# A change to a kernel

A Trainium2 kernel in raw Bass. Each change is traced through the code before it is run; then its result is given, and at the end why.

## The inputs

From the reference program:

~~~python
kernel_name = 'mk_perceiver_d2_seqx_r4_0a54f1'
~~~

The reference program's inputs, by name, type and shape:

~~~text
x: float32 [2, 256, 256]
ctx_1024: float32 [2, 4096, 256]
mask_BxS2_bk1: bool [2, 4096]
L0_xattn_Wq: float32 [256, 256]
L0_xattn_Wk: float32 [256, 256]
L0_xattn_Wv: float32 [256, 256]
L0_xattn_Wo: float32 [256, 256]
L0_attn_W_qkv: float32 [256, 768]
L0_attn_u_qkv: float32 [768]
L0_attn_sigma_qkv: float32 [1]
L0_attn_W_proj: float32 [256, 256]
L0_attn_u_proj: float32 [256]
L0_attn_sigma_proj: float32 [1]
L0_ffn_P_w: float32 [64, 256]
L0_ffn_U1: float32 [12, 64]
L0_ffn_U2: float32 [12, 64]
L0_ffn_U3: float32 [12, 64]
L0_ffn_W1: float32 [12, 256, 256]
L0_ffn_W2: float32 [12, 256, 256]
L0_ffn_b2: float32 [12, 256]
L1_xattn_Wq: float32 [256, 1024]
L1_xattn_bq: float32 [1024]
L1_xattn_Wk: float32 [256, 1024]
L1_xattn_bk: float32 [1024]
L1_xattn_Wv: float32 [256, 1024]
L1_xattn_bv: float32 [1024]
L1_xattn_Wo: float32 [1024, 256]
L1_xattn_bo: float32 [256]
L1_xattn_ln_gamma: float32 [256]
L1_xattn_ln_beta: float32 [256]
L1_attn_Wq: float32 [256, 256]
L1_attn_Wk: float32 [256, 256]
L1_attn_Wv: float32 [256, 256]
L1_attn_Wo: float32 [256, 256]
L1_ffn_w_gate: float32 [768, 256]
L1_ffn_w_up: float32 [768, 256]
L1_ffn_w_down: float32 [256, 768]
~~~

## The kernel

This version passes the check below. Parts that the changes do not touch are left out, as marked.

~~~python
import concourse.bass as bass
from concourse import mybir
from contextlib import ExitStack
F32 = mybir.dt.float32
F16 = mybir.dt.float16
BF16 = mybir.dt.bfloat16
U8 = mybir.dt.uint8
ALU = mybir.AluOpType
ACT = mybir.ActivationFunctionType
AX = mybir.AxisListType
P = 128
B = 2
SQ = 256
# ... lines 14 to 43 left out
    def sb(self, name, shape, dt, scope=None):
        return (scope or self.ctx).enter_context(self.nc.sbuf_tensor(name, shape, dt))
    def sem(self, name):
        self.sems.append(self.sem_scope.enter_context(self.nc.semaphore(name)))
        return self.sems[-1]
# ... lines 49 to 70 left out
    loaded, made = chip.sem("x_loaded"), chip.sem("const_made")
# ... lines 72 to 86 left out
def layer_norm(chip, tag, after=()):
    nc = chip.nc
    with ExitStack() as scope:
# ... lines 90 to 95 left out
        with nc.Block() as block:
# ... lines 97 to 101 left out
            def _(dve):
# ... lines 103 to 108 left out
                dve.tensor_scalar(ve[:], mv[:, :, 1], 1e-5, None, ALU.add).then_inc(var, 1)
                dve.wait_ge(rstd, 1)
                for t in range(NT):
                    dve.tensor_scalar(chip.xn[:, t, :], chip.x[:, t, :], mv[:, t, 0:1], rs[:, t:t + 1],
                                      ALU.subtract, ALU.mult).then_inc(xn_done, 1)
# ... lines 114 to 135 left out
        self.loaded = chip.sem(f"{tag}_pld")
# ... lines 137 to 156 left out
def project_context(chip, context, mask, mask_out, scratch, beside):
# ... lines 158 to 167 left out
    NTILE = len(tiles)
    NB = 4
# ... lines 170 to 172 left out
    with ExitStack() as scope:
# ... lines 174 to 192 left out
        def halves(j, n):
            l, kind, m, s = tiles[n]
            bank = chip.banks[(j * NTILE + n) % NB]
# ... lines 196 to 201 left out
        with nc.Block() as block:
# ... lines 203 to 240 left out
            def _(pe):
                with pe.Fori(0, PAIRS) as it:
                    for j in range(2):
                        pe.wait_ge(c_lo, it * 2 + (j + 1))
                        for n, (l, kind, m, s) in enumerate(tiles):
                            if j == 0 and (n == 0 or tiles[n - 1][:2] != (l, kind)):
                                pe.wait_ge(w_lo, 2 * l + (2 if kind == "v" else 1))
                            pe.wait_ge(lo_done, tile_no(it, j, n + 1))
                            bank = chip.banks[(j * NTILE + n) % NB]
# ... lines 250 to 292 left out
            def _(dve):
# ... lines 294 to 301 left out
                dve.tensor_scalar(m16[:], m8[:], 60000.0, -60000.0, ALU.mult, ALU.add).then_inc(mask_made, 1)
                def step(it, j, last):
                    for n, (l, kind, m, s) in enumerate(tiles):
# ... lines 305 to 309 left out
                        if l == 1 and kind == "k":
                            dve.scalar_tensor_tensor(out=lo, in0=src, scalar=bk[:, m:m + 1], in1=hi,
                                                     op0=ALU.add, op1=ALU.subtract).then_inc(lo_done, 1)
# ... lines 313 to 319 left out
def project_queries(chip, tag, weight, bias_q, hd, q_dram, early=None):
    nc = chip.nc
    MT = NH * hd // P
    with ExitStack() as scope:
# ... lines 324 to 327 left out
        loaded, ready, hi, lo, out = (chip.sem(f"{tag}_{n}") for n in ("ld", "rdy", "hi", "lo", "out"))
        with nc.Block() as block:
            @block.sync
            def _(sp):
# ... lines 332 to 335 left out
                qd = q_dram.rearrange("h (m p) t -> h p m t", p=P)
                sp.wait_ge(hi, MT)
                sp.dma_start(qd[0], qh[:]).then_inc(out, 16)
                sp.wait_ge(lo, MT)
                sp.dma_start(qd[1], ql[:]).then_inc(out, 16)
# ... lines 341 to 362 left out
            def _(dve):
                for m in range(MT):
# ... lines 365 to 367 left out
                    else:
                        dve.scalar_tensor_tensor(out=ql[:, m, :], in0=chip.banks[m % 4], scalar=bq[:, m:m + 1],
                                                 in1=qh[:, m, :], op0=ALU.add, op1=ALU.subtract).then_inc(lo, 1)
class CrossBuffers:
    def __init__(self, chip, tag, hd, scope, q_dram, k_dram, v_dram):
        self.hd, self.q_dram, self.k_dram, self.v_dram = hd, q_dram, k_dram, v_dram
# ... lines 374 to 377 left out
        else:
            self.k1 = [chip.sb(f"{tag}_k1{w}", [P, SK], F16, scope) for w in range(4)]
            self.k2 = [chip.sb(f"{tag}_k2{w}", [KR, SK], F16, scope) for w in range(4)]
            self.q1 = [chip.sb(f"{tag}_q1{w}", [P, SQ], F16, scope) for w in range(4)]
        self.qa = [chip.sb(f"{tag}_qa{w}", [KR, SQ], F16, scope) for w in range(4)]
        self.qb = [chip.sb(f"{tag}_qb{w}", [KR, SQ], F16, scope) for w in range(4)]
        self.v = [chip.sb(f"{tag}_v{w}", [P, SK // P, 1 + 2 * hd], F16, scope) for w in range(4)]
        self.loaded = [chip.sem(f"{tag}_ld{w}") for w in range(4)]
        self.rows_in = [chip.sem(f"{tag}_rows{w}") for w in range(4)]
    def load_keys_values(self, eng, it, w):
        b, j, hd = w // 2, w % 2, self.hd
# ... lines 389 to 393 left out
        for buf, at, half in places:
# ... lines 395 to 397 left out
    def load_queries(self, eng, it, w):
        b, j, hd = w // 2, w % 2, self.hd
        toks, head = slice(b * SQ, (b + 1) * SQ), bass.ds(it * (2 * hd) + j * hd, hd)
        if hd == 16:
            places = ((self.qa[w], 0, 0), (self.qa[w], 16, 0), (self.qa[w], 32, 1))
        else:
            places = ((self.q1[w], 0, 0), (self.q1[w], 64, 0), (self.qa[w], 0, 1))
        for buf, at, half in places:
            eng.dma_start(buf[at:at + hd, :], self.q_dram[half, head, toks]).then_inc(self.loaded[w], 16)
class SmallCrossBuffers:
    def __init__(self, chip, tag, scope, q_dram, k_dram, v_dram):
        self.q_dram, self.k_dram, self.v_dram = q_dram, k_dram, v_dram
        self.k = [chip.sb(f"{tag}_k{w}", [P, SK // 2], F16, scope) for w in range(4)]
        self.qa = [chip.sb(f"{tag}_qa{w}", [P, SQ], F16, scope) for w in range(4)]
        self.qb = [chip.sb(f"{tag}_qb{w}", [P, SQ], F16, scope) for w in range(4)]
        self.v = [chip.sb(f"{tag}_v{w}", [P, SK // P, 33], F16, scope) for w in range(4)]
        self.vf = [chip.sb(f"{tag}_vf{w}", [P, SK // P, 32], F32, scope) for w in range(4)]
        self.loaded = [chip.sem(f"{tag}_ld{w}") for w in range(4)]
        self.rows_in = [chip.sem(f"{tag}_rows{w}") for w in range(4)]
    def load_rows(self, eng, w, mask_rows, key_rows, q_rows):
        b, half = w // 2, SK // 2
        for h in range(2):
            ks = slice(h * half, (h + 1) * half)
            eng.dma_start(self.k[w][64 * h + 48:64 * h + 49, :], mask_rows[b:b + 1, ks]).then_inc(self.rows_in[w], 16)
            eng.dma_start(self.k[w][64 * h + 49:64 * h + 51, :], key_rows[:, ks]).then_inc(self.rows_in[w], 16)
            eng.dma_start(self.qa[w][64 * h + 48:64 * h + 64, :], q_rows).then_inc(self.rows_in[w], 16)
    def load(self, eng, it, w):
        b, j, half = w // 2, w % 2, SK // 2
        head = bass.ds(it * 32 + j * 16, 16)
        for h in range(2):
            ks = slice(b * SK + h * half, b * SK + (h + 1) * half)
            for at, part in ((0, 0), (16, 1), (32, 0)):
                eng.dma_start(self.k[w][64 * h + at:64 * h + at + 16, :], self.k_dram[part, head, ks]).then_inc(self.loaded[w], 16)
            toks = slice(b * SQ, (b + 1) * SQ)
            for at, part in ((0, 0), (16, 0), (32, 1)):
                eng.dma_start(self.qa[w][64 * h + at:64 * h + at + 16, :], self.q_dram[part, head, toks]).then_inc(self.loaded[w], 16)
        vd = self.v_dram[bass.ds(it * 2 + j, 1), :, b * (SK // P):(b + 1) * (SK // P), :]
        eng.dma_start(self.v[w][:], vd.rearrange("h p c e -> p (h c) e")).then_inc(self.loaded[w], 16)
def cross_attention_small(chip, tag, buffers, att, mask_rows, key_rows, q_rows, fold, after=()):
    nc = chip.nc
    GR, GK, W, VL, NP = 8, 4, 4, 3, 8
    PAIRS = NH // 2
    UNITS = PAIRS * W
# ... lines 441 to 446 stand in the diff
        kbuf, qa, qb, v, vf, loaded, rows_in = (buffers.k, buffers.qa, buffers.qb, buffers.v, buffers.vf,
                                                buffers.loaded, buffers.rows_in)
        prob = [chip.sb(f"{tag}_p{i}", [P, GK, SQ], F32, scope) for i in range(NP)]
        mx = [chip.sb(f"{tag}_mx{i}", [P, 2, GR], F32, scope) for i in range(2)]
        nm = [chip.sb(f"{tag}_nm{i}", [P, 2], F32, scope) for i in range(2)]
# ... lines 452 to 467 stand in the diff
        def ahead(u, n):
            it, w = u[0], u[1] + n
            while w >= W:
                it, w = it + 1, w - W
            while w < 0:
                it, w = it - 1, w + W
            if isinstance(it, int) and not 0 <= it < PAIRS:
                return None
            return it, w
        def body_work(u, g):
            place = [2 * g, 2 * g + 1, 2 * g + 2][0 if g < 4 else 1 if g < 6 else 2]
            pair = (ahead(u, 1), 6 + g) if g < 2 else (ahead(u, 2), g - 2)
            work = [(place + h, "c", pair[0], 2 * pair[1] + h) for h in range(2)]
            if g == 4:
                work.insert(0, (8, "t", ahead(u, 1), 0))
            if g == 5:
                work.append((13, "x", ahead(u, -1), 0))
            return [a for a in work if a[2] is not None]
        def bank(place):
            return abank[place % 3]
        def chunks_before(u, place):
            return nth(u, 16, 28 + (place if place < 8 else place - 1 if place < 13 else place - 2))
        def wait_free(eng, u, place):
            p, b = place - 3, u
            while True:
                if p < 0:
                    p, b = p + USES, (b[0], b[1] - 1)
                if isinstance(b[0], int) and b[0] * W + b[1] < -2:
                    return
                kinds = {at: kind for g in range(GR) for at, kind, _a, _n in body_work(b, g)}
# ... lines 498 to 500 left out
            if kinds[p] == "t":
                eng.wait_ge(qb_done, nth(b, 1, 2))
            elif kinds[p] == "x":
                eng.wait_ge(x_done, nth(b, 1, 0))
            else:
                eng.wait_ge(chunk_done, chunks_before(b, p) + 1)
# ... lines 507 to 516 left out
        def real(u):
            return not (isinstance(u[0], int) and u[0] * W + u[1] < 0)
        def is_first(u):
            return isinstance(u[0], int) and u[0] * W + u[1] == 0
        with nc.Block() as block:
            @block.sync
            def _(sp):
# ... lines 524 to 530 left out
                with sp.Fori(0, PAIRS - 1) as it:
                    for w in range(W):
                        hold(sp, pv_done, nth((it, w), GR, GR), passed)
# ... lines 534 to 536 left out
            def _(pe):
                def scores(u, g):
                    w = u[1]
                    if g == 0:
                        pe.wait_ge(qb_done, nth(u, 1, 1))
                    if not (is_first(u) and g < 2):
                        pe.wait_ge(p_ready, nth(u, GR, g - 1))
                    for j in range(2):
                        for h in range(2):
                            r, c = slice(64 * h, 64 * h + 64), 2 * h + j
                            last = pe.matmul(chip.s_ps[g % 2][:, c * SQ:(c + 1) * SQ], kbuf[w][r, (2 * g + j) * P:(2 * g + j + 1) * P],
                                             qb[w][r, :], start=True, stop=True)
                    last.then_inc(s_ready, 1)
                def chunk(u, place, a, n):
                    w, qt, c, h = a[1], n // 8, n // 2 % 4, n % 2
                    if n == 0:
# ... lines 553 to 558 stand in the diff
                def negated_maxima(u, place, a):
                    pe.wait_ge(mcol_done, nth(a, 2, 2))
                    out, i = bank(place), a[1] % 2
                    pe.matmul(out[:, 0:SQ], ident[:], qa[a[1]][:], start=True, stop=False, skip_group_check=True)
                    for qt in range(2):
                        last = pe.matmul(out[:, qt * P:(qt + 1) * P], mcol[i][:, qt].rearrange("p a c -> p (a c)"), ident[:],
                                         start=False, stop=(qt == 1), skip_group_check=True)
                    last.then_inc(qb_ready, 1)
                def folded(u, place, a):
                    pe.wait_ge(o_copied, nth(a, 1, 1))
                    for qt in range(2):
                        last = pe.matmul(bank(place)[:, qt * 32:qt * 32 + 32], o_sb[:, qt * P:(qt + 1) * P], fold_sb[:],
                                         start=True, stop=True)
                    last.then_inc(x_ready, 1)
                def values(u, g):
                    w = u[1]
                    if g == 0:
                        if not is_first(u):
                            pe.wait_ge(o_copied, nth(u, 1, 0))
                        pe.wait_ge(vf_done, nth(u, 1, 1))
                    pe.wait_ge(p_ready, nth(u, GR, g + 1))
                    for c in range(GK):
                        kt = 16 * (c // 2) + 2 * g + c % 2
                        last = pe.matmul(o[32 * c:32 * c + 32, 0:SQ], vf[w][:, kt, :], prob[g % NP][:, c, :],
                                         start=(g == 0), stop=(g == GR - 1), skip_group_check=True)
                    last.then_inc(pv_done, 1)
                def body(u):
                    for g in range(GR):
                        if real(u) or (u[1] == -1 and g >= 6):
                            s = u if g + 2 < GR else ahead(u, 1)
                            if s:
                                scores(s, (g + 2) % GR)
                        for place, kind, a, n in body_work(u, g):
                            wait_free(pe, u, place)
                            if kind == "c":
                                chunk(u, place, a, n)
                            elif kind == "t":
                                negated_maxima(u, place, a)
                            else:
                                folded(u, place, a)
                        if real(u):
                            if g >= VL:
                                values(u, g - VL)
                            elif not is_first(u):
                                values((u[0], u[1] - 1) if u[1] else (u[0] - 1, W - 1), GR + g - VL)
                pe.wait_ge(ident_made, 1)
                pe.wait_ge(fold_in, 16)
                all_units(pe, body)
                for g in range(GR - VL, GR):
                    values((PAIRS - 1, W - 1), g)
                pe.wait_ge(x_done, UNITS - 1)
                folded(None, 13, (PAIRS - 1, W - 1))
            @block.scalar
            def _(act):
                def queries(a, place):
                    act.wait_ge(qb_ready, nth(a, 1, 1))
                    act.activation(qb[a[1]][:], bank(place)[:, 0:SQ], ACT.Copy).then_inc(qb_done, 1)
# ... lines 616 to 625 stand in the diff
                        if not is_first(u):
# ... lines 627 to 632 stand in the diff
                            queries(ahead(u, 1), 8)
                all_units(act, body)
                copied((PAIRS - 1, W - 1))
            @block.gpsimd
            def _(pool):
# ... lines 638 to 649 stand in the diff
                    pool.wait_ge(nm_done, nth(a, 1, 1))
                    if not (isinstance(a[0], int) and a[0] * W + a[1] < 2):
                        pool.wait_ge(qb_ready, nth(a, 1, -1))
                    wide = nm[i][:].unsqueeze(2).to_broadcast([P, 2, 2])
                    pool.tensor_tensor(mcol[i][:, :, :, 49], wide, zero[:], ALU.add).then_inc(mcol_done, 1)
                    pool.wait_ge(mcol_done, nth(a, 2, 1))
                    pool.tensor_tensor(mcol[i][:, :, :, 50], wide, mcol[i][:, :, :, 49], ALU.subtract).then_inc(mcol_done, 1)
                def whole_values(a):
# ... lines 658 to 664 stand in the diff
                    whole_values(ahead(u, 1))
                all_units(pool, body)
            @block.vector
            def _(dve):
                for w in (0, 1):
# ... lines 670 to 678 stand in the diff
                    if not (isinstance(a[0], int) and a[0] * W + a[1] < 2):
                        dve.wait_ge(mcol_done, nth(a, 2, -2))
                    dve.tensor_reduce(nm[i][:], mx[i][:], AX.X, ALU.max, negate=True).then_inc(nm_done, 1)
                def output(place, a):
                    i, b, j = a[1] % 2, a[1] // 2, a[1] % 2
                    x = bank(place)[:, 0:64].rearrange("p (t e) -> p t e", e=32)
                    dve.wait_ge(x_ready, nth(a, 1, 1))
                    dve.reciprocal(rd[i][:], x[:, :, hd]).then_inc(rd_done, 1)
                    dve.wait_ge(rd_done, nth(a, 1, 1))
                    out = att[:, 2 * b:2 * b + 2, bass.ds(a[0] * (2 * hd) + j * hd, hd)]
                    dve.tensor_tensor(out, x[:, :, 0:hd], rd[i][:].unsqueeze(2).to_broadcast([P, 2, hd]), ALU.mult).then_inc(x_done, 1)
# ... lines 690 to 696 stand in the diff
                            elif kind == "x":
                                output(place, a)
                all_units(dve, body)
                output(13, (PAIRS - 1, W - 1))
                dve.wait_ge(x_done, UNITS)
def cross_attention(chip, tag, buffers, att, mask_rows=None, key_rows=None, q_rows=None, after=()):
    nc = chip.nc
    hd = buffers.hd
    small = hd == 16
    GR = 8
    GK = SK // P // GR
    NA = 2 * SK // 512
# ... lines 709 to 712 left out
    W = 4
# ... lines 714 to 718 left out
    with ExitStack() as scope:
        qa, qb, v, loaded, rows_in = buffers.qa, buffers.qb, buffers.v, buffers.loaded, buffers.rows_in
        if small:
            kbuf = buffers.k1
        else:
            k1, k2, q1 = buffers.k1, buffers.k2, buffers.q1
        prob = [chip.sb(f"{tag}_p{i}", [P, GK, SQ], F32, scope) for i in range(NP)]
        rest = [chip.sb(f"{tag}_r{i}", [P, GK, SQ], F16, scope) for i in range(NP)]
        mx = [chip.sb(f"{tag}_mx{i}", [P, 2, NA // 2], F32, scope) for i in range(2)]
        nm = [chip.sb(f"{tag}_nm{i}", [P, 2], F32, scope) for i in range(2)]
        nmh = [chip.sb(f"{tag}_nmh{i}", [P, 2], F16, scope) for i in range(2)]
        mcol = [chip.sb(f"{tag}_mcol{i}", [P, 2, P], F32, scope) for i in range(2)]
# ... lines 731 to 737 left out
        NLOAD = 7
        PRESETS = 3 if small else 1
        ROWS = 48 if small else 16
        cleared, passed = chip.sem(f"{tag}_cleared"), chip.sem(f"{tag}_passed")
        SP_, PP_, AP_, OP_ = 2, NP, 2, 8
        NPOOL = len(POOL_GROUPS)
        def k_pass2(w, c):
            ks = slice(c * P, (c + 1) * P)
            if small:
                return [(kbuf[w][:, ks], qb[w][:, :])]
            return [(k1[w][:, ks], q1[w][:, :]), (k2[w][:, ks], qb[w][:, :])]
        def k_pass1(w, qt, c):
            qs, ks = slice(qt * P, (qt + 1) * P), slice(c * 512, (c + 1) * 512)
            if small:
                return qa[w][:, qs], kbuf[w][:, ks]
# ... lines 753 to 757 left out
        def ahead(it, w, n):
            w += n
            if w >= W:
                w, it = w - W, it + 1
                if isinstance(it, int) and it >= PAIRS:
                    return None
            return it, w
# ... lines 765 to 802 left out
        with nc.Block() as block:
            @block.sync
            def _(sp):
                for w in range(W):
                    sp.wait_ge(preset[w], PRESETS)
                    if small:
                        sp.dma_start(kbuf[w][48:49, :], mask_rows[w // 2:w // 2 + 1, :]).then_inc(rows_in[w], 16)
                        sp.dma_start(kbuf[w][49:51, :], key_rows).then_inc(rows_in[w], 16)
# ... lines 811 to 820 left out
            def _(pe):
# ... lines 822 to 832 left out
                def maxima(u, n):
# ... lines 834 to 839 left out
                    else:
                        if n == 0:
                            pe.wait_ge(preset[w], PRESETS)
                            pe.wait_ge(rows_in[w], ROWS)
                            pe.wait_ge(loaded[w], it * (16 * NLOAD) + 16 * NLOAD)
# ... lines 845 to 847 left out
                def values(it, w, g, half):
# ... lines 849 to 852 left out
                    if g in POOL_GROUPS:
                        pe.wait_ge(rest_pool, it * (W * NPOOL) + (w * NPOOL + POOL_GROUPS.index(g) + 1))
                    else:
                        n = len(VECTOR_GROUPS)
                        pe.wait_ge(rest_dve, it * (2 * W * n) + 2 * (w * n + VECTOR_GROUPS.index(g) + 1))
# ... lines 858 to 898 left out
            def _(act):
                for w in range(W):
                    act.wait_ge(preset[w], PRESETS)
                    if small:
                        act.dma_start(qa[w][48:64, :], q_rows).then_inc(rows_in[w], 16)
                    buffers.load_queries(act, 0, w)
                def unit(it, w):
                    for g in range(GR):
                        act.wait_ge(s_ready, group_no(it, w, g) + 1)
                        act.wait_ge(pv_done, group_no(it, w, g) + 1)
                        act.activation(prob[g % NP][:], chip.s_ps[g % 2][:].rearrange("p (c q) -> p c q", q=SQ),
                                       ACT.Exp, scale=hd ** -0.5).then_inc(p_ready, 1)
# ... lines 911 to 916 left out
            def _(pool):
                for i in range(2):
                    pool.memset(mcol[i][:], 0.0).then_inc(cleared, 1)
# ... lines 920 to 928 left out
            def _(dve):
                def maxima(u, n):
                    it, w = u
                    dve.wait_ge(a_ready, a_use(it, w, n) + 1)
                    if n == "t":
                        dve.tensor_tensor(qb[w][0:KR, :], a_bank(it, w, n)[0:KR, 0:SQ], qa[w][0:KR, :], ALU.add).then_inc(a_done, 1)
# ... lines 935 to 937 left out
                    if n == NA - 1:
# ... lines 939 to 941 left out
                        dve.tensor_reduce(nm[i][:], mx[i][:], AX.X, ALU.max, negate=True).then_inc(m_step, 1)
# ... lines 943 to 945 left out
                        dve.tensor_copy(mcol[i][:, :, MC], nmh[i][:]).then_inc(m_step, 1)
                        dve.tensor_tensor(mcol[i][:, :, MC + 1], nm[i][:], nmh[i][:], ALU.subtract).then_inc(m_step, 1)
                def output(it, w):
# ... lines 949 to 954 left out
                    dve.tensor_tensor(ov[i][:], o[:, :, 1:1 + hd], ov[i][:], ALU.add).then_inc(o_step, 1)
# ... lines 956 to 958 left out
                    dve.tensor_tensor(out, ov[i][:], rd[i][:].unsqueeze(2).to_broadcast([P, 2, hd]), ALU.mult).then_inc(o_step, 1)
                def first():
# ... lines 961 to 964 left out
                    else:
                        for w in range(W):
                            dve.memset(qa[w][64:66, :], 0.0).then_inc(preset[w], 1)
# ... lines 968 to 973 left out
                    dve.wait_ge(cleared, 2)
# ... lines 975 to 994 left out
def rows_project(chip, tag, src, dims, weight, finish, bias_in=None, after=()):
# ... lines 996 to 1047 left out
def add_to_x(chip):
    def finish(dve, t, done):
        dve.tensor_tensor(chip.x[:, t, :], chip.banks[t][:, 0:D], chip.x[:, t, :], ALU.add).then_inc(done, 1)
    return finish
class NormRows:
    def __init__(self, chip, scope, bo, gamma, beta):
        self.chip, self.src = chip, (bo, gamma, beta)
# ... lines 1055 to 1057 left out
        self.loaded, self.made = chip.sem("nr_ld"), chip.sem("nr_made")
# ... lines 1059 to 1063 left out
    def work(self, pool):
        pool.wait_ge(self.loaded, 48)
        pool.tensor_tensor(self.residual[:], self.chip.xn[:], self.wide(0), ALU.add).then_inc(self.made, 1)
        pool.tensor_tensor(self.shifted[:], self.chip.x[:], self.wide(2), ALU.add).then_inc(self.made, 1)
def normed_output(chip, tag, acc, rows):
    nc = chip.nc
    with ExitStack() as scope:
# ... lines 1071 to 1075 left out
        with nc.Block() as block:
# ... lines 1077 to 1081 left out
            def _(dve):
# ... lines 1083 to 1088 left out
                dve.tensor_scalar(ve[:], mv[:, :, 1], 1e-5, None, ALU.add).then_inc(var, 1)
                dve.wait_ge(rstd, 1)
                for t in range(NT):
                    dve.tensor_scalar(acc[:, t, :], acc[:, t, :], mv[:, t, 0:1], rs[:, t:t + 1],
                                      ALU.subtract, ALU.mult).then_inc(step, 1)
                dve.wait_ge(step, 3 * NT)
                dve.tensor_tensor(acc[:], acc[:], rows.wide(1), ALU.mult).then_inc(step, 1)
                dve.wait_ge(step, 1 + 3 * NT)
                dve.tensor_tensor(chip.x[:], rows.shifted[:], acc[:], ALU.add).then_inc(step, 1)
# ... lines 1098 to 1100 left out
        self.chip, self.n, self.out = chip, n, out
# ... lines 1102 to 1108 left out
        self.loaded, self.step = chip.sem(f"{tag}_ld"), chip.sem(f"{tag}_step")
# ... lines 1110 to 1148 left out
def self_attention(chip, tag, weights, select, att, beside, scale=None, mask=None, centre=None, scales=None):
# ... lines 1150 to 1152 left out
    with ExitStack() as scope:
# ... lines 1154 to 1194 left out
        with nc.Block() as block:
# ... lines 1196 to 1309 left out
            def _(act):
                if scale is not None:
                    act.activation(s4[:], scale, ACT.Copy, scale=0.25).then_inc(s4d, 1)
# ... lines 1313 to 1315 left out
                for u in range(NT):
                    act.wait_ge(sl, u + 1)
                    source, out = use(u)
                    act.activation(out, source, ACT.Copy, scale=(scale if scale is not None else 1.0)).then_inc(vhd, 1)
                for n in range(NQK + LAG):
# ... lines 1321 to 1332 left out
                    if 0 <= m < NQK:
# ... lines 1334 to 1336 left out
                        act.activation(hi[m % 2][:], src(m), ACT.Copy, scale=scale_of(m)).then_inc(hid, 1)
# ... lines 1338 to 1365 left out
            def _(dve):
# ... lines 1367 to 1372 left out
                for u in range(NT):
# ... lines 1374 to 1376 left out
                    dve.scalar_tensor_tensor(out=low, in0=source, scalar=(scale if scale is not None else 1.0), in1=out,
                                             op0=ALU.mult, op1=ALU.subtract).then_inc(vld, 1)
                for n in range(NQK + LAG):
                    m = n if centre is None else n - 2
                    if 0 <= m < NQK:
                        dve.wait_ge(hid, m + 1)
                        dve.scalar_tensor_tensor(out=lo[m % 2][:], in0=src(m), scalar=scale_of(m), in1=hi[m % 2][:],
                                                 op0=ALU.mult, op1=ALU.subtract).then_inc(lod, 1)
# ... lines 1385 to 1396 left out
                def output(i):
# ... lines 1398 to 1405 left out
                    dve.tensor_tensor(pw[i % 2][:], halves[:, :, 0, :], pw[i % 2][:], ALU.add).then_inc(pwd, 1)
                    dve.wait_ge(pwd, 2 * i + 2)
                    dve.tensor_tensor(att[:, t, g * 64:(g + 1) * 64].rearrange("p (b a e) -> p b a e", b=2, e=16),
                                      pw[i % 2][:].rearrange("p (b a) e -> p b a e", b=2), inv, ALU.mult).then_inc(od, 1)
# ... lines 1410 to 1424 left out
class ExpertWeights:
# ... lines 1426 to 1438 left out
        self.loaded, self.split = chip.sem("ew_ld"), chip.sem("ew_split")
    def loads(self, sp):
        for i in range(2):
            sp.dma_start(self.ws[i][:], self.src[i].rearrange("(k p) n -> p k n", p=P)).then_inc(self.loaded, 16)
        for place, source in self.router:
            sp.dma_start(place, source).then_inc(self.router_loaded, 16)
# ... lines 1445 to 1451 left out
def experts(chip, tag, weights):
# ... lines 1453 to 1455 left out
    with ExitStack() as scope:
# ... lines 1457 to 1475 left out
        with nc.Block() as block:
# ... lines 1477 to 1537 left out
            def _(dve):
# ... lines 1539 to 1553 left out
                dve.tensor_tensor(eq[:].rearrange("p c i j -> p c (i j)"), eq[:].rearrange("p c i j -> p c (i j)"),
                                  tr_[:].rearrange("p i j -> p (i j)").unsqueeze(1).to_broadcast([P, NC3, L * L]), ALU.mult).then_inc(rt, 1)
                dve.wait_ge(rt, 3)
                dve.tensor_tensor(gt[:], gt[:], eq[:], ALU.add).then_inc(rt, 1)
                dve.wait_ge(rt, 4)
                dve.tensor_reduce(rk[:], gt[:], AX.X, ALU.add).then_inc(rt, 1)
# ... lines 1560 to 1564 left out
                dve.tensor_tensor(ez[:], ez[:], rk[:], ALU.mult).then_inc(rt, 1)
                dve.wait_ge(rt, 8)
                dve.tensor_reduce(mz[:], ez[:], AX.X, ALU.add).then_inc(rt, 1)
# ... lines 1568 to 1570 left out
                dve.tensor_tensor(cz[:], ez[:], mz[:].unsqueeze(2).to_broadcast([P, NC3, L]), ALU.mult).then_inc(rt, 1)
                dve.wait_ge(rt, 10)
                for i in range(2):
# ... lines 1574 to 1577 left out
                    for n, (e, t) in enumerate(tiles):
                        m = i * NTL + n
                        dve.wait_ge(ep, m + 1)
                        for h in range(2):
                            src = chip.banks[4 + n % 4][:, h * D:(h + 1) * D]
                            c = cz[:, t * 3 + i, 2 * e + h:2 * e + h + 1]
                            if e == 0 and h == 0:
                                dve.tensor_scalar(y[i][:, t, :], src, c, None, ALU.mult).then_inc(acc, 1)
                            else:
                                dve.wait_ge(acc, 2 * m + h if h else 2 * (m - NT) + 2)
                                dve.scalar_tensor_tensor(out=y[i][:, t, :], in0=src, scalar=c, in1=y[i][:, t, :],
                                                         op0=ALU.mult, op1=ALU.add).then_inc(acc, 1)
                dve.wait_ge(acc, 4 * NTL)
                dve.tensor_tensor(chip.x[:], chip.x[:], y[1][:], ALU.add).then_inc(zc, 1)
                dve.wait_ge(bp, 1)
                dve.wait_ge(zc, 3)
                for t in range(NT):
                    dve.tensor_tensor(chip.x[:, t, :], chip.banks[t // 2][:, (t % 2) * D:(t % 2 + 1) * D], chip.x[:, t, :],
                                      ALU.add).then_inc(zc, 1)
                dve.wait_ge(zc, 3 + NT)
MAGIC = 12582912.0
class DequantisedWeights:
# ... lines 1600 to 1606 left out
        self.loaded, self.step, self.scaled = (chip.sem(f"{tag}_{n}") for n in ("ld", "step", "scaled"))
# ... lines 1608 to 1622 left out
    def scales(self, dve, i):
# ... lines 1624 to 1627 left out
        dve.tensor_scalar(s[:], s[:], 1.0 / 7.0, 1e-12, ALU.mult, ALU.max).then_inc(self.scaled, 1)
# ... lines 1629 to 1646 left out
def quantised_ffn(chip, tag, dequantised, upT, gateT, downT, out_dram):
    nc = chip.nc
    I6 = 6
    QM = 32767.0
    with ExitStack() as scope:
# ... lines 1652 to 1662 left out
        st, amd, ard, mm, ev, sgd, dn, out, qd = (chip.sem(f"{tag}_{x}") for x in ("st", "amd", "ard", "mm", "ev", "sgd", "dn", "out", "qd"))
        stored, tr, tro = chip.sem(f"{tag}_stored"), chip.sem(f"{tag}_tr"), chip.sem(f"{tag}_tro")
        with nc.Block() as block:
            @block.vector
            def _(dve):
# ... lines 1668 to 1673 left out
                def scale(i, factor=1.0 / QM):
# ... lines 1675 to 1680 left out
                def qdq(i, t, src):
                    scale(i)
                    rounded(t, src, rc[:, i:i + 1])
                    dve.tensor_scalar(t, t, MAGIC, sc[:, i:i + 1], ALU.subtract, ALU.mult).then_inc(qd, 1)
# ... lines 1685 to 1698 left out
                dve.wait_ge(qd, 3)
# ... lines 1700 to 1713 left out
                dve.tensor_scalar(gate[:], gate[:], MAGIC, sc[:, 4:5], ALU.subtract, ALU.mult).then_inc(qd, 1)
                for t in range(NT):
                    dve.wait_ge(dn, t + 1)
                    dve.tensor_tensor(chip.x[:, t, :], chip.banks[t][:, 0:D], chip.x[:, t, :], ALU.add).then_inc(out, 1)
# ... lines 1718 to 1724 left out
            def _(pe):
# ... lines 1726 to 1732 left out
                pe.wait_ge(qd, 1)
# ... lines 1734 to 1743 left out
                pe.wait_ge(qd, 4)
# ... lines 1745 to 1750 left out
            def _(act):
# ... lines 1752 to 1757 left out
                act.wait_ge(qd, 2)
# ... lines 1759 to 1761 left out
                act.activation(sg[:], sg[:], ACT.Identity, bias=magic[:], scale=65536.0).then_inc(sgd, 1)
# ... lines 1763 to 1769 left out
def perceiver(nc, t, out):
    with ExitStack() as ctx:
        chip = Chip(nc, ctx)
# ... lines 1773 to 1788 left out
        with ExitStack() as block0:
# ... lines 1790 to 1798 left out
            with ExitStack() as scope:
# ... lines 1800 to 1803 left out
                def finish(dve, n, done):
                    dve.scalar_tensor_tensor(out=chip.x[:, n, :], in0=chip.banks[n][:, 0:D], scalar=sc[:, 1:2],
                                             in1=chip.x[:, n, :], op0=ALU.mult, op1=ALU.add).then_inc(done, 1)
# ... lines 1807 to 1810 left out
        with ExitStack() as scope:
            acc = chip.sb("acc1", [P, NT, D], F32, scope)
            att = chip.sb("att2", [P, NT, NH * 64], F32, scope)
            with ExitStack() as inner:
                buffers = CrossBuffers(chip, "x1", 64, inner, queries[1], *scratch[1])
                def early(sp):
                    for w in range(4):
                        sp.dma_start(buffers.k2[w][64:66, :], t["ones2"]).then_inc(buffers.rows_in[w], 16)
# ... lines 1819 to 1826 left out
            def finish(dve, n, done):
                if n == 0:
                    dve.wait_ge(rows.made, 2)
                dve.tensor_tensor(acc[:, n, :], chip.banks[n][:, 0:D], rows.residual[:, n, :], ALU.add).then_inc(done, 1)
# ... lines 1831 to 1846 left out
def kernel(**inputs):
# ... lines 1848 to 1861 left out
        centre[0, s, s] = np.eye(16) - 1 / 16
        centre[1, s, 32 * h + 16] = 1 / 15
    select = np.zeros((2, 2, 2, P, P), np.float16)
    for kind, halves in enumerate(((0, 0, 1), (0, 1, 0))):
        for at, half in enumerate(halves):
            for pair in range(2):
                for h in range(2):
                    i = 32 * (2 * pair + h)
                    o = 64 * h + 17 * at
                    select[kind, half, pair, i:i + 17, o:o + 17] = np.eye(17)
    select = select.reshape(8, P, P)
# ... lines 1873 to 1879 stand in the diff
        "mask": a("mask_BxS2_bk1"),
        "ones2": np.ones((2, SK), np.float16), "qrows": qrows, "fold": fold.reshape(P, 32),
        "a0q": a("L0_xattn_Wq").T, "a0k": a("L0_xattn_Wk").T, "a0v": a("L0_xattn_Wv").T, "a0o": a("L0_xattn_Wo").T,
        "s0w": qkv, "s0q": pad_heads(qkv[:, 0:D]), "s0k": pad_heads(qkv[:, D:2 * D]), "s0v": qkv[:, 2 * D:],
        "s0u": a("L0_attn_u_qkv"), "s0s": a("L0_attn_sigma_qkv"), "s0p": a("L0_attn_W_proj"),
        "s0pu": a("L0_attn_u_proj"), "s0ps": a("L0_attn_sigma_proj"),
        "causal": np.triu(np.full((P, P), -1e30, np.float32), 1), "select": select,
        "f0p": a("L0_ffn_P_w").T, "f0u": np.concatenate([a("L0_ffn_U1"), a("L0_ffn_U2"), a("L0_ffn_U3")]).T,
        "f0w1": a("L0_ffn_W1").transpose(2, 0, 1).reshape(D, 12 * D),
        "f0w2": a("L0_ffn_W2").transpose(2, 0, 1).reshape(D, 12 * D), "f0b": a("L0_ffn_b2"),
        "tri": np.tril(np.ones((12, 12), np.float32), -1),
# ... lines 1891 to 1899 left out
    for name, value in host.items():
        value = np.ascontiguousarray(value)
        arrays[f"in_{name}"] = value
        t[name] = nc.dram_tensor(f"in_{name}", value.shape, mybir.dt.from_np(value.dtype), kind="ExternalInput").ap()
    out = nc.dram_tensor("out_0", (TOK, D), F32, kind="ExternalOutput").ap()
    perceiver(nc, t, out)
    r = run_bass_kernel_spmd(nc, [arrays], core_ids=[0])
    return r.results[0]["out_0"].reshape(B, SQ, D)
~~~

## The check

Each version is built for the chip and then run in the instruction-level simulator with its race detector on. The run must end, and the outputs must be finite and agree with the reference within bounds. A version can fail by a data race, a semaphore race, a deadlock, NaN or inf, wrong values, a read of memory that it has not written, or a refusal by the build. The simulator fills memory that was never written with NaN and refuses most reads of bytes that still belong to an earlier tile.

## Change 1, to the kernel above

~~~diff
--- before.py
+++ after.py
@@ -441,6 +441,7 @@
     hd = 16
     NLOAD, ROWS, PRESETS = 13, 6, 2
     USES = 18
+    SHARED = (2, 6)
     abank = [chip.a_ps[0], chip.a_ps[1], chip.o_ps[0]]
     o = chip.o_ps[1]
     with ExitStack() as scope:
@@ -452,16 +453,23 @@
         mcol = [chip.sb(f"{tag}_mcol{i}", [P, 2, 2, 64], F16, scope) for i in range(2)]
         ident = chip.sb(f"{tag}_ident", [P, P], F16, scope)
         fold_sb = chip.sb(f"{tag}_fold", [P, 32], F32, scope)
+        chunk_sb = [chip.sb(f"{tag}_csb{i}", [P, 512], F32, scope) for i in range(2)]
+        larger = chip.sb(f"{tag}_larger", [P, 512], BF16, scope)
         o_sb = chip.sb(f"{tag}_osb", [P, SQ], F32, scope)
+        qd = [chip.sb(f"{tag}_qd{i}", [P, SQ], F16, scope) for i in range(2)]
+        sign = chip.sb(f"{tag}_sign", [P, SQ], F16, scope)
         zero = chip.sb(f"{tag}_zero", [P, 2, 2], F32, scope)
         rd = [chip.sb(f"{tag}_rd{i}", [P, 2], F32, scope) for i in range(2)]
         preset = [chip.sem(f"{tag}_preset{w}") for w in range(W)]
         s_ready, p_ready, pv_done = chip.sem(f"{tag}_s"), chip.sem(f"{tag}_p"), chip.sem(f"{tag}_pv")
         chunk_ready, chunk_done = chip.sem(f"{tag}_c"), chip.sem(f"{tag}_cd")
+        chunk_copied = chip.sem(f"{tag}_cc")
+        qd_made = chip.sem(f"{tag}_qdm")
         nm_done, mcol_done = chip.sem(f"{tag}_nm"), chip.sem(f"{tag}_mc")
         qb_ready, qb_done = chip.sem(f"{tag}_qr"), chip.sem(f"{tag}_qd")
         o_copied, x_ready, x_done, rd_done = (chip.sem(f"{tag}_{n}") for n in ("oc", "xr", "xd", "rdd"))
         vf_done, ones_set, fold_in = chip.sem(f"{tag}_vf"), chip.sem(f"{tag}_ones"), chip.sem(f"{tag}_fold")
+        mx_set = chip.sem(f"{tag}_mxs")
         cleared, ident_made, passed = chip.sem(f"{tag}_cl"), chip.sem(f"{tag}_id"), chip.sem(f"{tag}_ps")
         def nth(u, per, plus):
             return u[0] * (W * per) + (u[1] * per + plus)
@@ -553,6 +561,11 @@
                         pe.wait_ge(preset[w], PRESETS)
                         pe.wait_ge(rows_in[w], 16 * ROWS)
                         pe.wait_ge(loaded[w], a[0] * (16 * NLOAD) + 16 * NLOAD)
+                    if n in (0, 8):
+                        pe.wait_ge(qd_made, nth(a, 1, 1))
+                        pe.matmul(bank(place)[:], qd[w % 2][:, qt * P:(qt + 1) * P], kbuf[w][:, c * 512:(c + 1) * 512],
+                                  start=True, stop=True).then_inc(chunk_ready, 1)
+                        return
                     r = slice(64 * h, 64 * h + 64)
                     pe.matmul(bank(place)[:], qa[w][r, qt * P:(qt + 1) * P], kbuf[w][r, c * 512:(c + 1) * 512],
                               start=True, stop=True).then_inc(chunk_ready, 1)
@@ -616,10 +629,18 @@
                 def copied(a):
                     act.wait_ge(pv_done, nth(a, GR, GR))
                     act.activation(o_sb[:], o[:, 0:SQ], ACT.Copy).then_inc(o_copied, 1)
+                def difference(u, g):
+                    place = [a[0] for a in body_work(u, g) if a[1] == "c"][0]
+                    act.wait_ge(chunk_ready, chunks_before(u, place) + 2)
+                    if not (isinstance(u[0], int) and u[0] * W + u[1] == -2):
+                        act.wait_ge(chunk_done, chunks_before(u, place) - 14)
+                    act.activation(chunk_sb[SHARED.index(g)][:], bank(place)[:], ACT.Relu).then_inc(chunk_copied, 1)
                 def body(u):
                     if not real(u):
+                        difference(u, 2)
                         if u[1] == -1:
                             queries((0, 0), 8)
+                        difference(u, 6)
                         return
                     for g in range(GR):
                         act.wait_ge(s_ready, nth(u, GR, g + 1))
@@ -627,6 +648,8 @@
                             act.wait_ge(pv_done, nth(u, GR, g + 1 - NP))
                         act.activation(prob[g % NP][:], chip.s_ps[g % 2][:].rearrange("p (c q) -> p c q", q=SQ),
                                        ACT.Exp, scale=hd ** -0.5).then_inc(p_ready, 1)
+                        if g - 1 in SHARED and ahead(u, 2):
+                            difference(u, g - 1)
                         if g == 4 and ahead(u, -1):
                             copied(ahead(u, -1))
                         if g == 5 and ahead(u, 1):
@@ -638,12 +661,18 @@
                 for w in (2, 3):
                     for t in (kbuf[w], qa[w]):
                         pool.memset(t[:], 0.0).then_inc(preset[w], 1)
+                for w in range(W):
+                    pool.memset(vf[w][:, :, hd:32], 1.0).then_inc(ones_set, 1)
                 for i in range(2):
                     pool.memset(mcol[i][:], 0.0).then_inc(cleared, 1)
+                    pool.wait_ge(cleared, 2 * i + 1)
+                    pool.memset(mcol[i][:, :, :, 48], 32736.0).then_inc(cleared, 1)
                 pool.memset(zero[:], 0.0).then_inc(cleared, 1)
-                for w in range(W):
-                    pool.memset(vf[w][:, :, hd:32], 1.0).then_inc(ones_set, 1)
-                pool.wait_ge(cleared, 3)
+                pool.memset(sign[:], 1.0).then_inc(cleared, 1)
+                pool.wait_ge(ones_set, W)
+                pool.wait_ge(cleared, 6)
+                pool.memset(sign[64:128, :], -1.0).then_inc(cleared, 1)
+                pool.wait_ge(cleared, 7)
                 pool.wait_ge(ones_set, W)
                 def maximum_columns(a):
                     i = a[1] % 2
@@ -658,7 +687,16 @@
                     w = a[1]
                     pool.wait_ge(loaded[w], a[0] * (16 * NLOAD) + 16 * NLOAD)
                     pool.tensor_tensor(vf[w][:, :, 0:hd], v[w][:, :, 1:1 + hd], v[w][:, :, 1 + hd:33], ALU.add).then_inc(vf_done, 1)
+                def signed_queries(u, a):
+                    w = a[1]
+                    pool.wait_ge(loaded[w], a[0] * (16 * NLOAD) + 16 * NLOAD)
+                    pool.wait_ge(rows_in[w], 16 * ROWS)
+                    if not (isinstance(a[0], int) and a[0] * W + w < 2):
+                        pool.wait_ge(chunk_ready, nth(u, 16, 10))
+                    pool.tensor_tensor(qd[w % 2][:], qa[w][:], sign[:], ALU.mult).then_inc(qd_made, 1)
                 def body(u):
+                    if ahead(u, 2):
+                        signed_queries(u, ahead(u, 2))
                     if u[1] == -2 or not ahead(u, 1):
                         return
                     maximum_columns(ahead(u, 1))
@@ -670,9 +708,17 @@
                     for t in (kbuf[w], qa[w]):
                         dve.memset(t[:], 0.0).then_inc(preset[w], 1)
                 dve.tensor_copy(ident[:], chip.ident[:]).then_inc(ident_made, 1)
+                for i in range(2):
+                    dve.memset(mx[i][:], -3.0e38).then_inc(mx_set, 1)
+                dve.wait_ge(mx_set, 2)
                 def chunk_maximum(u, place, a, n):
                     dve.wait_ge(chunk_ready, chunks_before(u, place) + 1)
                     dve.tensor_reduce(mx[a[1] % 2][:, n // 8, n % 8:n % 8 + 1], bank(place)[:], AX.X, ALU.max).then_inc(chunk_done, 1)
+                def pair_maximum(u, g, place, a, n):
+                    dve.wait_ge(chunk_copied, nth(u, 2, 5 + SHARED.index(g)))
+                    m = mx[a[1] % 2][:, n // 8, n % 8:n % 8 + 1]
+                    dve.tensor_tensor_reduce(out=larger[:], in0=bank(place + 1)[:], in1=chunk_sb[SHARED.index(g)][:], op0=ALU.add, op1=ALU.max,
+                                             scale=1.0, scalar=-3.0e38, accum_out=m).then_inc(chunk_done, 2)
                 def maximum(u, a):
                     i = a[1] % 2
                     dve.wait_ge(chunk_done, chunks_before(u, 3) + 1)
@@ -690,7 +736,10 @@
                 def body(u):
                     for g in range(GR):
                         for place, kind, a, n in body_work(u, g):
-                            if kind == "c":
+                            if kind == "c" and g in SHARED:
+                                if n % 2 == 0:
+                                    pair_maximum(u, g, place, a, n)
+                            elif kind == "c":
                                 chunk_maximum(u, place, a, n)
                                 if n == 15:
                                     maximum(u, a)
@@ -1873,7 +1922,7 @@
     fold = np.zeros((4, 32, 32), np.float32)
     fold[:, np.arange(17), np.arange(17)] = 1.0
     qrows = np.zeros((16, SQ), np.float16)
-    qrows[0] = 32768.0
+    qrows[0] = 32.0
     qkv = a("L0_attn_W_qkv")
     host = {
         "x": a("x").reshape(TOK, D), "ctxT": a("ctx_1024").reshape(B * SK, D).T,
~~~

### Trace

1. Hunks in order.
- `SHARED = (2, 6)`, a Python constant.
- New SBUF: `chunk_sb` (2 x [P,512] F32), `larger` (BF16), `qd` (2, F16), `sign`. New semaphores: `chunk_copied`, `qd_made`, `mx_set`.
- PE `chunk`: for n = 0 and 8, a 128-row matmul of `qd` and `kbuf` into `bank(place)`.
- ACT: `difference(u, g)` applies Relu from the bank into `chunk_sb`. It is called in the two lead-in bodies and at g = 3 and 7 of real bodies.
- Pool: the `ones_set` memsets move up. Column 48 of `mcol` becomes 32736, `sign` is filled, and the `cleared` counts change. `signed_queries` writes `qd`.
- DVE: `mx` is preset to -3.0e38, and `pair_maximum` replaces two reductions, with `chunk_done` rising by 2.
- Host: `qrows[0]` goes from 32768 to 32.

2. Arithmetic. `body_work` gives g = 2 pair 0 (n = 0, 1) and g = 6 pair 4 (n = 8, 9), so `SHARED` matches `n in (0, 8)`. Rows 0-63 of `kbuf` hold key half 0 and rows 64-127 half 1. `sign` is -1 on rows 64-127, so the matmul gives s0 - s1. Relu of that plus s1, from `bank(place + 1)`, is max(s0, s1). The sign and the half agree.

3. Does the mask survive 32 in place of 32768? The first pass gives -60000 * 32 = -1.92e6, still far below any score. For the second pass `negated_maxima` adds `mcol` columns to `qa`: 32 + 32736 = 32768 at rows 48 and 112. F16 spacing below 32768 is 16, and 32736 = 2046 * 16 is exact. Rounding near 1.92e6 is about 0.125 per addition. It can shift the maximum by a few units at most, and a shift cancels between numerator and denominator. The other printed users of a mask row are in the `small` branch of `cross_attention`; the printed `CrossBuffers` is built with 64. Values stay right.

4. `mx` columns. n = 0 writes `mx[...][:, 0, 0:1]` and n = 8 writes `[:, 1, 0:1]`. Columns 1 of both rows are no longer written, yet `maximum` reduces over all of `mx[i]`. The line `dve.memset(mx[i][:], -3.0e38)` with `wait_ge(mx_set, 2)` fills them, and nothing overwrites them later.

5. `cleared` counts. The first mcol memset raises it to 1 and the wait is for 1; column 48 raises it to 2. The second goes to 3, waits for 3, then 4. `zero` is 5 and `sign` 6, then `wait_ge(cleared, 6)`; the lower half is 7, then wait 7. Each wait equals the full count issued, so every Pool overwrite across its cores is ordered. The Trainium skill's GPSIMD page says program order does not order the Q7 cores; here semaphores do. The moved `ones_set` memsets are still awaited at W.

6. Is `qd` written before it is read, and not overwritten early? Pool at u = -2 makes unit 0, so `qd_made` = 1; PE for unit 0 waits `nth(a, 1, 1)` = 1. For u = 0 Pool makes unit 2 into `qd[0]`, last read by unit 0 at n = 8, which is chunk_ready 9; it waits `nth(u, 16, 10)` = 10. For u = 5 it waits 90, while unit 5's n = 8 is count 89. The waits on `loaded[w]` and `rows_in[w]` cover all 128 rows of `qa`: 48 plus 16 in each half. The next load into `qa[w]` is held on `pv_done` of the same unit, which PE reaches only after its `qd_made` wait. The new Pool read is therefore ordered before that DMA.

7. Counts of `chunk_copied` and `chunk_ready`. At u = -2, g = 2, place is 4 and `chunks_before` = -32 + 32 = 0. ACT waits for 2, so n = 0 and 1 are both written. DVE waits `nth(u, 2, 5)` = 1. At g = 6, place is 14: -32 + 28 + 12 = 8, ACT waits 10, DVE waits 2. At u = 0, g = 2 ACT waits 34 and DVE 5; two differences per body make it the fifth. The last two units have `ahead(u, 2)` None, and both ACT and DVE skip there.

8. `chunk_sb` reuse: `chunks_before(u, place) - 14` at u = -1, g = 2 is 16 - 14 = 2, the count after the previous pair's +2; at g = 6 it is 24 - 14 = 10. Both are exact. Only u = -2 skips it, when nothing was there before.

9. Bank reuse. `wait_free` for place 7 goes to place 4: chunk_done at least 32 + 1 in u = 0, and the pair jumps 32 to 34. That increment follows the ACT read through `chunk_copied`, so PE overwrites neither bank early. Place 0 of the next unit looks at place 15, count 42, met by the jump from 40 to 42. Within a pair ACT reads `bank(place)` first, then DVE reads `bank(place + 1)`; PE is at most in the third bank. No collision arises.

10. `larger` is written by each pair on DVE: is the overwrite ordered? From g = 2 to g = 6, PE's place 14 waits place 11 (chunk_done 39 at u = 0), and its chunk_ready reaches DVE through ACT, so the earlier 34 is known complete. From g = 6 to the next g = 2, `maximum` waits `chunks_before(u, 3) + 1`, all chunks of the unit. Both are ordered, and nobody reads `larger`.

11. Deadlock at g = 2 of a real body: PE place 7 (g = 3) needs the pair, the pair needs `difference(u, 2)`, which sits after exp(u, 3). That exp needs scores(u, 3), issued in PE body g = 1, and `pv_done` of an earlier unit. Then `copied(u - 1)` on ACT at g = 4 needs values(u - 1, 7), issued at PE g = 2 after places 4 and 5, whose bank waits are only for places 1 and 2. At g = 7, place 17 waits for place 14's pair and so for exp(u, 7), whose scores were issued at PE g = 5. No cycle. In the lead-in, ACT at u = -1 runs difference, queries, difference, the same order as PE's places 4, 8 and 14.

12. Pool's new wait in body(u) is for the load of unit u + 2, held on `pv_done` of unit u - 2. Those values finish in PE body(u - 1), which needs only what Pool body(u - 1) made. No cycle closes.

13. Legality. `pair_maximum` has one PSUM input (`bank(place + 1)`) and one SBUF input, and an fp32 accumulator; the BF16 result goes to SBUF. The Pool product touches SBUF only. ACT may read PSUM. A +2 on `chunk_done` is new here; the Trainium skill overview lists compute semaphores as stepping by 1, but shows no refusal of 2 by the builder. About 6.5 KiB per partition is added; the total cannot be formed from the printed lines.

14. Weighing. No fault was followed to a failure. Residual doubts are the builder's view of the combined reduce with +2, and space. The riskiest new access is DVE reading `bank(place + 1)` and `chunk_sb`; `dve.wait_ge(chunk_copied, nth(u, 2, 5 + SHARED.index(g)))` closes it, with ACT's `+ 2` wait behind it. The forecast is a pass.

Verdict before the run: it passes the check (chance of passing: 77 in 100).

### Result

The version passed the check.

## Why change 1 passed

A near version failed with a data race:

~~~text
RaceCondition: Serialization hazard (Pool instruction with Q7 core 4 writing SBUF partitions 64-79 then Pool instruction with Q7 core 0 writing SBUF partitions 64-79): the earlier instruction is Pool instruction #124 and engine Pool is only synchronized with Pool instructions through #122 when the current instruction issues; two Q7 cores both reading, or both writing, the same 16 SBUF partitions at the same time can corrupt data and hang the Pool engine (seen on trn2 hardware). Make the Pool engine wait for the earlier instruction's completion before it issues the current one.
Earlier instruction:
[cut]
~~~

From that version to this one:

~~~diff
--- before.py
+++ after.py
@@ -662,4 +662,6 @@
                     for t in (kbuf[w], qa[w]):
                         pool.memset(t[:], 0.0).then_inc(preset[w], 1)
+                for w in range(W):
+                    pool.memset(vf[w][:, :, hd:32], 1.0).then_inc(ones_set, 1)
                 for i in range(2):
                     pool.memset(mcol[i][:], 0.0).then_inc(cleared, 1)
@@ -667,8 +669,8 @@
                     pool.memset(mcol[i][:, :, :, 48], 32736.0).then_inc(cleared, 1)
                 pool.memset(zero[:], 0.0).then_inc(cleared, 1)
-                pool.memset(sign[0:64, :], 1.0).then_inc(cleared, 1)
+                pool.memset(sign[:], 1.0).then_inc(cleared, 1)
+                pool.wait_ge(ones_set, W)
+                pool.wait_ge(cleared, 6)
                 pool.memset(sign[64:128, :], -1.0).then_inc(cleared, 1)
-                for w in range(W):
-                    pool.memset(vf[w][:, :, hd:32], 1.0).then_inc(ones_set, 1)
                 pool.wait_ge(cleared, 7)
                 pool.wait_ge(ones_set, W)
~~~

The place that could most easily break is `pool.memset(sign[64:128, :], -1.0)`. Pool cores are counted from the operand's start partition, so core 0 writes partitions 64-79 here. In a memset over all 128 partitions, core 4 writes them. Two cores writing the same 16 partitions at once is the hazard the message names, even where the bytes differ.

`pool.wait_ge(cleared, 6)` holds the line back. Six increments precede it: two per `mcol`, one for `zero`, one for `sign[:]`. `pool.wait_ge(ones_set, W)` covers the `vf` memsets, and `pool.wait_ge(cleared, 7)` orders what follows.

In the near version the last wait before this memset was `2 * i + 1` = 3. The second column-48 memset and the `zero` memset, both on 128 partitions, were still unawaited. `sign[0:64, :]` uses cores 0-3 only, so it cannot be the core 4 writer. Instruction #124 is likely one of those two; the message's cut leaves the pair open. The near version also issued the full-partition `vf` memsets straight after the half memset, the same hazard in reverse (not run as a reported error); moving them up removes it.

The rule comes from the message. The GPSIMD page supports only that consecutive Pool instructions do not synchronise the cores.

On a chip. No chip run of this version is shown, and a pass in the simulator leaves that open.

The trace in hindsight. The forecast was right. Step 5 decided it, quoting the wait for 6 and the wait for 7 that protect the half memset. Its reason was narrower than the rule: it closed "every Pool overwrite across its cores", which concerns shared bytes, and did not note that a start at partition 64 gives those partitions to other cores whatever tensor is written. Steps 6 and 9 lean partly on left-out lines, in the load's `hold` and in `wait_free`. The pass settles, for build and simulator, step 13's doubts about the `chunk_done` step of 2, the combined reduce and space.

To carry over. When a Pool instruction starts at a nonzero partition, check that a wait or an explicit drain separates it from Pool neighbours, before and after, in which a different core reads the same 16 partitions that it reads, or writes the same 16 that it writes, even in different tensors.
